# A change to a kernel

A Trainium2 kernel in raw Bass for eight cores. Each change is traced through the code before it is run; then its result is given, and at the end why.

## The inputs

From the reference program:

~~~python
kernel_name = 'mk_xattn_ffn_d4_seqx_r8_1b7636'
~~~

The reference program's inputs, by name, type and shape, before any split over the cores:

~~~text
x: float32 [8, 128, 128]
ctx_1024: float32 [8, 128, 128]
L0_xattn_in_proj_w: float32 [384, 128]
L0_xattn_in_proj_b: float32 [384]
L0_xattn_out_w: float32 [128, 128]
L0_xattn_out_b: float32 [128]
L0_ffn_ln_gamma: float32 [128]
L0_ffn_ln_beta: float32 [128]
L0_ffn_abel_w: float32 [128, 128]
L0_ffn_abel_b: float32 [128]
L0_ffn_moe_gate_w: float32 [128, 8]
L0_ffn_moe_gate_b: float32 [8]
L0_ffn_ew1: float32 [8, 128, 256]
L0_ffn_eb1: float32 [8, 256]
L0_ffn_ew2: float32 [8, 256, 128]
L0_ffn_eb2: float32 [8, 128]
L0_ffn_gens: float32 [3, 128, 128]
L0_ffn_gc_w: float32 [256, 1]
L0_ffn_gc_b: float32 [1]
L1_xattn_Wq: float32 [128, 128]
L1_xattn_bq: float32 [128]
L1_xattn_Wk: float32 [128, 128]
L1_xattn_bk: float32 [128]
L1_xattn_Wv: float32 [128, 128]
L1_xattn_bv: float32 [128]
L1_xattn_Wo: float32 [128, 128]
L1_xattn_bo: float32 [128]
L1_xattn_w1: float32 [64, 3]
L1_xattn_b1: float32 [64]
L1_xattn_w2: float32 [64, 64]
L1_xattn_b2: float32 [64]
L1_xattn_w3: float32 [1, 64]
L1_xattn_b3: float32 [1]
L1_ffn_w1: float32 [8, 512, 128]
L1_ffn_w2: float32 [8, 128, 256]
L1_ffn_router_w: float32 [8, 128]
L2_xattn_Wq: float32 [128, 128]
L2_xattn_Wk: float32 [128, 128]
L2_xattn_Wv: float32 [128, 128]
L2_xattn_Wo: float32 [128, 128]
L2_ffn_w_gate: float32 [512, 128]
L2_ffn_w_up: float32 [512, 128]
L2_ffn_w_down: float32 [128, 512]
L3_xattn_Wq: float32 [128, 512]
L3_xattn_Wkv: float32 [128, 1024]
L3_xattn_null_kv: float32 [2, 64]
L3_xattn_ln_q_g: float32 [512]
L3_xattn_ln_q_b: float32 [512]
L3_xattn_ln_out_g: float32 [512]
L3_xattn_ln_out_b: float32 [512]
L3_xattn_Wout: float32 [512, 128]
L3_ffn_gate_w: float32 [128, 8]
L3_ffn_gate_b: float32 [8]
L3_ffn_w1: float32 [8, 128, 512]
L3_ffn_b1: float32 [8, 512]
L3_ffn_w2: float32 [8, 512, 128]
L3_ffn_b2: float32 [8, 128]
~~~

## The kernel

This version passes the check below. Parts that the changes do not touch are left out, as marked.

~~~python
import concourse.bass as bass
from concourse import mybir
from contextlib import ExitStack
CORES = 8
T, D = 128, 128
NH, HD = 16, 8
GR, HG = 4, 4
E = 8
EPS = 1e-5
NEG = -1.0e30
LOG_T_MIN, LOG_T_MAX = -2.302585092994046, 2.302585092994046
LN2 = 0.6931471805599453
LOG_SCALE = -1.5 * LN2
MAGIC = 1.5 * 2.0 ** 23
LH, LD = 8, 64
INNER = LH * LD
BLOCKS = INNER // 128
SQUARINGS = 4
ROOT = 177.0 ** 0.5
X3 = 2.0 / 3.0
X1, X2 = X3 * (1 + ROOT) / 88, X3 * (1 + ROOT) / 352
X4, X5 = (-271 + 29 * ROOT) / (315 * X3), 11 * (-1 + ROOT) / (1260 * X3)
X6, X7 = 11 * (-9 + ROOT) / (5040 * X3), (89 - ROOT) / (5040 * X3 ** 2)
Y2 = (857 - 58 * ROOT) / 630
CONST_COLS = dict(ident=128, iota8=8, mask4=4, ind16=16, causal_q=128, causal_k=128)
PARAM_COLS = dict(
# ... lines 27 to 33 left out
LOADS = [("l0_wq", "l0_bv"), ("l0_wo", "gc_b"), ("l1_wq", "l1_gate"), ("l2_wq", "null_v"), ("l2_wg", "l2_wd"),
         ("l3_wq", "l3_b2")]
ROW_COLS = dict(l0_bo=128, l1_bo=128, abel_b=128)
MOE_W = [(256, 256, 2), (512, 256, 0), (512, 512, 4)]
EXPERTS_PER_LOAD = 2
def places(cols):
    at, out = 0, {}
    for name, width in cols.items():
        out[name] = (at, width)
        at += width
    return out, at
CONST_AT, CONST_N = places(CONST_COLS)
PARAM_AT, PARAM_N = places(PARAM_COLS)
ROW_AT, ROW_N = places(ROW_COLS)
def build(nc, x_in, ctx_in, gens_in, consts_in, params_in, rows_in, moe0_in, moe1_in, moe2_in, out):
    fp32, bf16, u32 = mybir.dt.float32, mybir.dt.bfloat16, mybir.dt.uint32
    ALU, ACT, AX = mybir.AluOpType, mybir.ActivationFunctionType, mybir.AxisListType
    moe_in = [moe0_in, moe1_in, moe2_in]
    HG_SCALE = HD ** -0.5
    ctx = ExitStack()
    with ctx:
        def sb(name, shape, dt=fp32):
            return ctx.enter_context(nc.sbuf_tensor(name, shape, dt))
        def sem(name):
            return ctx.enter_context(nc.semaphore(name))
# ... lines 59 to 67 left out
        def experts_of(tile, m):
            return tile[:].rearrange("p (e n) -> p e n", n=sum(MOE_W[m]))
        def expert(m, e):
            if m == 2 and e >= E // 2:
                return experts_of(moe0, 2)[:, e - E // 2]
            return experts_of([moe0, moe1, moe2][m], m)[:, e]
# ... lines 74 to 77 left out
        def const(name):
            at, n = CONST_AT[name]
            return consts[:, at:at + n]
        def par(name, lo=0, n=None):
            at, width = PARAM_AT[name]
            return params[:, at + lo:at + (width if n is None else lo + n)]
        def row(name, lo=0, n=None):
            at, width = ROW_AT[name]
            return rows[:, at + lo:at + (width if n is None else lo + n)]
# ... lines 87 to 100 left out
        V = sb("V", [T, 3, D])
# ... lines 102 to 106 left out
        def head_columns(half, first):
            at = half * 8 * 128 + first
            return Vz[:, at:at + 8 * (128 + HD)].rearrange("p (h s) -> p h s", s=128 + HD)[:, :, 0:HD]
# ... lines 110 to 113 left out
        F = sb("F", [128, 3, NH])
# ... lines 115 to 133 left out
        RING = 4
# ... lines 135 to 161 left out
        km = sb("km", [128, 5, BLOCKS])
        blocks = lambda a: a.rearrange("p (j n) -> p j n", j=BLOCKS)
        qe, o3, qs, qeT, EkT, Ek, Bd = [late[:, INNER * k:INNER * (k + 1)] for k in range(3, 10)]
        qeT, EkT, Bd = blocks(qeT), blocks(EkT), blocks(Bd)
        nullpart = blocks(late[:, 10 * INNER:10 * INNER + BLOCKS * LD])
        qg = late[:, 0:2 * INNER].rearrange("p (k n) -> p k n", k=2)
        gwo, V3 = blocks(wr[:, 0]), wr[:, 1]
        Bs = gjunk[:].rearrange("p k (s n) -> p (k s) n", n=LD)
# ... lines 170 to 177 left out
        bank = [ctx.enter_context(nc.psum_tensor(f"bank{i}", [128, 512], fp32)) for i in range(8)]
# ... lines 179 to 183 left out
        ones_made, vz_made, caus_made, bd_made, ident_made, gamma_made, gwo_made = [sem(n) for n in (
            "ones_made", "vz_made", "caus_made", "bd_made", "ident_made", "gamma_made", "gwo_made")]
        dchain, pchain = sem("dchain"), sem("pchain")
        x_ready, mv_ready, xn_ready, xnT_ps, xnT_ready = [sem(n) for n in (
            "x_ready", "mv_ready", "xn_ready", "xnT_ps", "xnT_ready")]
        kv_ps, k_ready, km_ready, v_ready = [sem(n) for n in ("kv_ps", "k_ready", "km_ready", "v_ready")]
        q_ps, q_ready, s_ps, max_ready, st_ps, exp_ready, av_done, oT_ready, out_ps = [
            sem(n) for n in ("q_ps", "q_ready", "s_ps", "max_ready", "st_ps", "exp_ready", "av_done",
                             "oT_ready", "out_ps")]
        vz_ready, tanh_gate = sem("vz_ready"), sem("tanh_gate")
        negF_ready, w1_made, stat_ready, stat_half, feat_ready, mlp_ps, mlp_ready, logt_ready, tinv_ready, ein_ready = [sem(n) for n in (
            "negF_ready", "w1_made", "stat_ready", "stat_half", "feat_ready", "mlp_ps", "mlp_ready", "logt_ready", "tinv_ready", "ein_ready")]
        gen_ps, gen2_ready, lift_ready, mid_ready, pw_ready, sq_ps, sq_ready = [sem(n) for n in (
            "gen_ps", "gen2_ready", "lift_ready", "mid_ready", "pw_ready", "sq_ps", "sq_ready")]
        turn_ready = sem("turn_ready")
        high_summed, low_summed = sem("high_summed"), sem("low_summed")
        head_exp_ready, rstd_ps, rstd_row_ready, q_scaled = [sem(n) for n in (
            "head_exp_ready", "rstd_ps", "rstd_row_ready", "q_scaled")]
        centred_ready, late_ready = sem("centred_ready"), sem("late_ready")
        wgt_ready, wT_ps, wT_ready, bias_ps = [sem(n) for n in ("wgt_ready", "wT_ps", "wT_ready", "bias_ps")]
        acc_done = [sem(f"acc_done{m}") for m in range(3)]
        veps_ready, rstd_ready, ve3_ready, rs3_ready, neghalf_made = [sem(n) for n in (
            "veps_ready", "rstd_ready", "ve3_ready", "rs3_ready", "neghalf_made")]
        lg_ps, gap_ready, gap_done = sem("lg_ps"), sem("gap_ready"), sem("gap_done")
        up_ps, h_ready, down_ps = [[sem(f"{n}{m}") for m in range(3)]
                                               for n in ("up_ps", "h_ready", "down_ps")]
        abel_ps, abel_ready, xres_ready, y_ready, yT_ps, yT_ready, r_ps, gz_ready, tanh_ready = [sem(n) for n in (
            "abel_ps", "abel_ready", "xres_ready", "y_ready", "yT_ps", "yT_ready", "r_ps", "gz_ready",
            "tanh_ready")]
        wabs_ready, wtot_ps, wsc_ready, wq_ready = [sem(n) for n in ("wabs_ready", "wtot_ps", "wsc_ready", "wq_ready")]
        xq_ready, xqT_ps, xqT_ready, asc_ready, gu_ps, gate_ready, hq_ready, hqT_ps, hqT_ready, dn_ps = [sem(n) for n in (
            "xq_ready", "xqT_ps", "xqT_ready", "asc_ready", "gu_ps", "gate_ready", "hq_ready", "hqT_ps", "hqT_ready", "dn_ps")]
        kT3_ps, kmax_ready, ekT_ready, ek_ps, ek_ready, v3_ps, v3_ready, ctx_ps, bd_ready, null_ready, null_made = [
            sem(n) for n in ("kT3_ps", "kmax_ready", "ekT_ready", "ek_ps", "ek_ready", "v3_ps", "v3_ready", "ctx_ps",
                             "bd_ready", "null_ready", "null_made")]
        lno_ps, lno_ready, q3_ps, qs_ready, qe_ready, qeT_ps, qeT_ready, o3_ps, o3_ready, o3T_ps, o3T_ready, y3_ps = [sem(n) for n in (
            "lno_ps", "lno_ready", "q3_ps", "qs_ready", "qe_ready", "qeT_ps", "qeT_ready", "o3_ps", "o3_ready", "o3T_ps", "o3T_ready", "y3_ps")]
        block = ctx.enter_context(nc.Block())
        HALVES = [slice(0, INNER // 2), slice(INNER // 2, INNER)]
        HEAD_HALVES = [slice(0, LH // 2), slice(LH // 2, LH)]
        QET_BANKS, O3_BANKS, O3T_BANKS = [1, 0], [2, 4], [3, 1]
        SCALED = 2.0 ** -SQUARINGS
        FOURTH = X2 * SCALED ** 4
        idt6 = ident.unsqueeze(1).broadcast_to([128, 6, 128])
        def flat(a):
            return a.rearrange("p a g n -> p (a g) n")
        TURN = {0: 1, 1: 2, 2: 3, 3: 4, 4: 5, 6: 6, 7: 7}
        CHUNKS = [w2 // 128 for _, w2, _ in MOE_W]
        S_BANKS = [[0, 1, 2, 5], [0, 1, 2, 3], [0, 1, 2, 3]]
        UP_RING = [[0, 1], [0, 1, 5, 3], [0, 1, 2, 3]]
        DOWN_BANKS = [[2, 3, 2, 3, 2, 3, 2, 7], [6, 7, 2], [6, 7]]
        up_at = lambda m, e: bank[UP_RING[m][e % len(UP_RING[m])]]
        down_at = lambda m, e: bank[DOWN_BANKS[m][e % len(DOWN_BANKS[m])]][:, 0:D]
        AV_BANKS = [[2, 5], [2, 3], [1, 2]]
        av_at = lambda K, half: bank[AV_BANKS[K][half]][:, 0:T]
        OUT_BANKS = [3, 5, 5]
        out_of = lambda K: bank[OUT_BANKS[K]][:, 0:D]
        ST_BANKS = [[3, 4, 0, 1], [7, 5, 4, 0], [6, 7, 5, 4]]
        RSTD_BANKS = {2: 0, 3: 6, 4: 5, 7: 6}
        RSTD_ROWS = {2: 1, 3: 2, 4: 3, 7: 4}
        LAG = [2, 3, 2]
        LATE = 6
        @block.sync
        def _(sp):
            def load_params(n):
                first, last = LOADS[n]
                lo, hi = PARAM_AT[first][0], sum(PARAM_AT[last])
                sp.dma_start(params[:, lo:hi], params_in[:, lo:hi]).then_inc(params_loaded[n], 16)
            def load_experts(m):
                for i in range(E // EXPERTS_PER_LOAD):
                    e = slice(EXPERTS_PER_LOAD * i, EXPERTS_PER_LOAD * (i + 1))
                    place, to = experts_of([moe0, moe1, moe2][m], m), e
                    if m == 2 and i >= E // EXPERTS_PER_LOAD // 2:
                        sp.wait_ge(down_ps[0], E)
                        place, to = experts_of(moe0, 2), slice(e.start - E // 2, e.stop - E // 2)
                    sp.dma_start(place[:, to, :], moe_in[m][:, e, :]).then_inc(moe_loaded[m][i], 16)
# ... lines 260 to 279 left out
        def _(pool):
            steps = [0]
            def link(ins):
                steps[0] += 1
                ins.then_inc(pchain, 1)
                pool.wait_ge(pchain, steps[0])
            def deviation(n):
                pool.wait_ge(veps_ready, n + 1 if n < 6 else n)
                nc.gpsimd.tensor_tensor(rstd[:, n:n + 1], veps[:, n:n + 1], neghalf[:], ALU.pow).then_inc(rstd_ready, 1)
            def deviation3(k):
                pool.wait_ge(ve3_ready, k + 1)
                nc.gpsimd.tensor_tensor(rs3[:, k:k + 1], ve3[:, k:k + 1], neghalf[:], ALU.pow).then_inc(rs3_ready, 1)
            nc.gpsimd.memset(ones[:], 1.0).then_inc(ones_made, 1)
            nc.gpsimd.memset(neghalf[:], -0.5).then_inc(neghalf_made, 1)
            nc.gpsimd.memset(log_gain[:], -LN2 - LOG_SCALE).then_inc(ones_made, 1)
            nc.gpsimd.memset(Vz[:], 0.0).then_inc(vz_made, 1)
            pool.wait_ge(vz_made, 1)
            for half in range(2):
                nc.gpsimd.memset(head_columns(half, 64 * (1 - half)), 1.0).then_inc(vz_made, 1)
            def value_columns(K):
                pool.wait_ge(v_ready, K + 1)
                if K:
                    pool.wait_ge(av_done, 2 * K)
                for half in range(2):
                    last = nc.gpsimd.tensor_copy(head_columns(half, 64 * half),
                                                 V[:, K, 64 * half:64 * half + 64].rearrange("p (h d) -> p h d", d=HD))
                last.then_inc(vz_ready, 1)
            def head_keys(K):
                pool.wait_ge(k_ready, K + 1)
                pool.wait_ge(st_ps, GR * K)
                in_group(Km[:], kT[:, K]).then_inc(km_ready, 1)
            def in_group(dst, src):
                return nc.gpsimd.tensor_tensor(dst.rearrange("p (s t) -> p s t", s=HG), src.unsqueeze(1).broadcast_to([D, HG, T]),
                                               const("mask4").unsqueeze(2).broadcast_to([D, HG, T]), ALU.mult)
            def weight_quant(k):
                w = par(("l2_wg", "l2_wu", "l2_wd")[k])
                link(nc.gpsimd.tensor_scalar(wr[:, 0], w, wsc[:, 1, k:k + 1], MAGIC, ALU.mult, ALU.add))
                link(nc.gpsimd.tensor_scalar(wr[:, 1], wr[:, 0], MAGIC, 1.0, ALU.subtract, ALU.min))
                nc.gpsimd.tensor_scalar(wq[:, k, :], wr[:, 1], -1.0, None, ALU.max).then_inc(wq_ready, 1)
                pool.wait_ge(wq_ready, k + 1)
            pool.wait_ge(neghalf_made, 1)
            deviation(0)
            pool.wait_ge(consts_loaded, 16)
            pool.wait_ge(gens_loaded, 16)
            link(nc.gpsimd.tensor_scalar(flat(scaled), flat(gen), X5 / X4 * SCALED, 0.0, ALU.mult, ALU.add))
            link(nc.gpsimd.tensor_tensor(flat(high), flat(scaled), idt6, ALU.add))
            value_columns(0)
            pool.wait_ge(gen2_ready, 2)
            link(nc.gpsimd.tensor_scalar(flat(scaled), flat(gen2), X6 / X4 * SCALED ** 2, 0.0, ALU.mult, ALU.add))
            link(nc.gpsimd.tensor_tensor(flat(high), flat(scaled), flat(high), ALU.add))
            nc.gpsimd.tensor_scalar(flat(scaled), flat(gen), SCALED, 0.0, ALU.mult, ALU.add).then_inc(high_summed, 1)
            pool.wait_ge(high_summed, 1)
            link(nc.gpsimd.tensor_tensor(flat(pw), flat(scaled), idt6, ALU.add))
            link(nc.gpsimd.tensor_scalar(flat(scaled), flat(gen2), Y2 * SCALED ** 2, 0.0, ALU.mult, ALU.add))
            nc.gpsimd.tensor_tensor(flat(pw), flat(scaled), flat(pw), ALU.add).then_inc(low_summed, 1)
            pool.wait_ge(params_loaded[1], 16)
            nc.gpsimd.tensor_scalar(gammac[:], par("ln_gamma"), (1.0 + EPS) ** -0.5, None, ALU.mult).then_inc(gamma_made, 1)
            deviation(1)
            pool.wait_ge(mv_ready, 1)
            pool.wait_ge(x_ready, 1)
            link(nc.gpsimd.tensor_tensor(rstd[:, 8:9], veps[:, 8:9], neghalf[:], ALU.pow))
            link(nc.gpsimd.tensor_scalar(xres[:, 0], x[:], mv[:, 1, 0:1], rstd[:, 8:9], ALU.subtract, ALU.mult))
            link(nc.gpsimd.tensor_tensor(xres[:, 1], xres[:, 0], x[:], ALU.add))
            value_columns(1)
            pool.wait_ge(abel_ready, 1)
            nc.gpsimd.tensor_scalar(abel[:, 1], abel[:, 0], 0.5, None, ALU.mult).then_inc(xres_ready, 1)
            pool.wait_ge(xres_ready, 1)
            nc.gpsimd.tensor_tensor(xres[:, 2], xres[:, 1], abel[:, 1], ALU.add).then_inc(xres_ready, 1)
            pool.wait_ge(masks_loaded, 16)
            nc.gpsimd.tensor_copy(causq[:], const("causal_q"))
            nc.gpsimd.tensor_copy(causk[:], const("causal_k")).then_inc(caus_made, 1)
            head_keys(1)
            pool.wait_ge(params_loaded[2], 16)
            for a, gain in enumerate((1.0 / (T * T), -1.0 / T, 1.0 / ((T - 1) * T))):
                nc.gpsimd.tensor_scalar(w1f[:, a], par("t_w1", 64 * a, 64), gain, None, ALU.mult).then_inc(w1_made, 1)
            nc.gpsimd.tensor_scalar(bqs[:], par("l1_bq"), HG_SCALE, None, ALU.mult).then_inc(w1_made, 1)
            deviation(2)
            pool.wait_ge(sq_ready, SQUARINGS + 2)
            nc.gpsimd.memset(Bd, 0.0).then_inc(bd_made, 1)
            pool.wait_ge(null_ready, 1)
            nc.gpsimd.tensor_tensor(nullpart, km[:, 3].unsqueeze(2).broadcast_to([128, BLOCKS, LD]),
                                    par("null_v").unsqueeze(1).broadcast_to([128, BLOCKS, LD]), ALU.mult).then_inc(null_made, 1)
            deviation(3)
            value_columns(2)
            head_keys(2)
            deviation(4)
            pool.wait_ge(q_ready, 3)
            pool.wait_ge(wsc_ready, 1)
            weight_quant(0)
            weight_quant(1)
            deviation(5)
            weight_quant(2)
            pool.wait_ge(params_loaded[5], 16)
            nc.gpsimd.tensor_tensor(gwo, par("l3_wo").rearrange("p (j d) -> p j d", j=BLOCKS),
                                    par("lno_g").unsqueeze(2).broadcast_to([128, BLOCKS, D]), ALU.mult).then_inc(gwo_made, 1)
            deviation3(0)
            deviation3(1)
            deviation(7)
        @block.scalar
        def _(act):
            copy = lambda dst, src: nc.scalar.activation(dst, src, ACT.Copy)
            def norm_turned(n):
                act.wait_ge(xnT_ps, TURN[n])
                src = bank[4][:, xnT_at]
                if n in (3, 7):
                    copy(rstd_row[:], src).then_inc(centred_ready, 1)
                else:
                    copy(xnT[:, n], src).then_inc(xnT_ready, 1)
            def keys_values(K, ps):
                act.wait_ge(kv_ps, K + 1)
# ... lines 390 to 393 left out
                if K == 2:
                    copy(kT[:, K], bank[ps][:, 0:128]).then_inc(k_ready, 1)
                elif K == 1:
                    nc.scalar.activation(kT[:, K], bank[ps][:, 0:128], ACT.Identity, bias=par(f"l{K}_bk"),
# ... lines 398 to 402 left out
            def values_copied(K, ps):
                copy(V[:, K], bank[ps][:, 128:256]).then_inc(v_ready, 1)
            def attention(K):
                if K != 1:
# ... lines 407 to 410 left out
                if K:
                    act.wait_ge(rstd_ps, RSTD_ROWS[2 * K])
                    copy(rstd_row[:], bank[RSTD_BANKS[2 * K]][:, 0:T]).then_inc(rstd_row_ready, 1)
                else:
                    act.wait_ge(q_ps, 1)
                if K == 1:
# ... lines 417 to 439 left out
                    act.wait_ge(ones_made, 2)
                    act.wait_ge(st_ps, 2 * GR)
                    nc.scalar.activation(tinv[:], logt[:], ACT.Exp, scale=-1.0, bias=log_gain[:]).then_inc(tinv_ready, 1)
                    act.wait_ge(tinv_ready, 1)
                    for h in range(HG):
                        nc.scalar.activation(Ex[:, T * h:T * (h + 1)], bank[ST_BANKS[1][0]][:, T * h:T * (h + 1)], ACT.Exp,
                                             scale=tinv[:, h:h + 1]).then_inc(head_exp_ready, 1)
                    for r in range(1, GR):
                        cols = slice(HG * T * r, HG * T * (r + 1))
                        act.wait_ge(ein_ready, r)
                        last = nc.scalar.activation(Ex[:, cols], Ein[:, cols], ACT.Exp)
                        last.then_inc(exp_ready, 2 if r == 1 else 1)
                else:
                    if K == 0:
                        nc.scalar.activation(qT[:, 0], src, ACT.Identity, bias=par("l0_bq")).then_inc(q_ready, 1)
                        values_copied(0, 3)
                        for a in range(2):
                            act.wait_ge(gen_ps, a + 1)
                            copy(gen2[:, a], bank[6 + a][:, 0:384].rearrange("p (g n) -> p g n", g=3)).then_inc(gen2_ready, 1)
                    for r in range(GR):
                        act.wait_ge(st_ps, GR * K + r + 1)
                        if K and r == 0:
                            act.wait_ge(av_done, 2 * K)
                        nc.scalar.activation(Ex[:, HG * T * r:HG * T * (r + 1)], bank[ST_BANKS[K][r]][:], ACT.Exp,
                                             scale=HG_SCALE).then_inc(exp_ready, 1)
                    if K == 0:
                        act.preload_act_table(ACT.Gelu)
            def squared_half(k, a):
                act.wait_ge(sq_ps, 2 * k + a + 1)
                return copy(pws[(k + 1) % 2][:, a], bank[6 + a][:, 0:384].rearrange("p (g n) -> p g n", g=3))
            def linear_keys():
                act.wait_ge(kmax_ready, 3)
                for j in range(BLOCKS):
                    nc.scalar.activation(EkT[:, j], bank[6][:, T * j:T * (j + 1)], ACT.Exp, bias=km[:, 1, j:j + 1],
                                         accum_out=km[:, 2, j:j + 1])
                nc.scalar.activation(km[:, 3], km[:, 0], ACT.Exp).then_inc(ekT_ready, 1)
            def experts(m):
                if m:
                    norm_turned([1, 3, 7][m])
                def router():
                    act.wait_ge(gap_ready, m + 1)
                    if m == 1:
                        nc.scalar.activation(pr[:], lg[:, 1], ACT.Exp, bias=sm[:, 1, 0:1],
                                             accum_out=sm[:, 1, 1:2]).then_inc(gap_done, 1)
                    else:
                        nc.scalar.activation(sm[:, m, 1:2], sm[:, m, 0:1], ACT.Tanh, scale=0.5).then_inc(gap_done, 1)
                if m == 0:
                    router()
                    act.wait_ge(abel_ps, 1)
                    nc.scalar.activation(abel[:, 0], bank[5][:, 0:128], ACT.Gelu).then_inc(abel_ready, 1)
                for e in range(E):
                    if m != 1 and e == 3:
                        act.wait_ge(wT_ps, 1 if m == 0 else 2)
                        if m == 0:
                            copy(late_wgt[:], bank[4][:, 0:2 * T])
                        copy(wT[:], bank[4][0:E, oT_at]).then_inc(wT_ready, 1)
                    src = up_at(m, e)
                    act.wait_ge(up_ps[m], e + 1)
                    if e >= RING:
                        act.wait_ge(down_ps[m], e - RING + 1)
                    if m == 1:
                        nc.scalar.activation(hg[:, e % RING], src[:, 0:256], ACT.Tanh, scale=0.5).then_inc(tanh_gate, 1)
                    else:
                        bias_at = sum(MOE_W[m][:2])
                        for c in range(CHUNKS[m]):
                            last = nc.scalar.activation(hs[:, e % RING, 128 * c:128 * (c + 1)], src[:, 128 * c:128 * (c + 1)],
                                                        ACT.Gelu, bias=expert(m, e)[:, bias_at + c:bias_at + c + 1])
                        last.then_inc(h_ready[m], 1)
                    if m == 0 and e == 0:
                        squared_half(1, 0).then_inc(turn_ready, 1)
                    if m == 0 and e == 1:
                        squared_half(1, 1).then_inc(sq_ready, 1)
                    if m and e == 0:
                        router()
                    if m == 1 and 2 <= e < 5:
                        act.wait_ge(params_loaded[4], 16)
                        nc.scalar.activation([qs, qe, o3][e - 2], par(("l2_wg", "l2_wu", "l2_wd")[e - 2]), ACT.Abs,
                                             accum_out=wabs[:, e - 2:e - 1]).then_inc(wabs_ready, 1)
                if m == 0:
                    act.wait_ge(yT_ps, 1)
                    copy(yT[:], bank[4][:, xnT_at]).then_inc(yT_ready, 1)
                    act.wait_ge(gz_ready, 2)
                    nc.scalar.activation(gz[:, 3:4], gz[:, 2:3], ACT.Tanh).then_inc(tanh_ready, 1)
                    act.preload_act_table(ACT.Exp)
            def bit_ffn():
                act.preload_act_table(ACT.Silu)
                act.wait_ge(gu_ps, 1)
                act.wait_ge(asc_ready, 1)
                for c in HALVES:
                    nc.scalar.activation(hgate[:, c], bank[0][:, c], ACT.Silu, scale=asc[:, 4:5]).then_inc(gate_ready, 1)
                act.preload_act_table(ACT.Exp)
            def linear_attention():
                norm_turned(6)
                act.wait_ge(lno_ps, 1)
                copy(lno, bank[6][:, 0:256].rearrange("p (k n) -> p k n", k=2)).then_inc(lno_ready, 1)
                for i, c in enumerate(HALVES):
                    act.wait_ge(qs_ready, i + 1)
                    nc.scalar.activation(qe[:, c], qs[:, c], ACT.Exp).then_inc(qe_ready, 1)
                for i, c in enumerate(HALVES):
                    act.wait_ge(qeT_ps, i + 1)
                    copy(qeT.rearrange("p j t -> p (j t)")[:, c], bank[QET_BANKS[i]][:, c]).then_inc(qeT_ready, 1)
                for i, c in enumerate(HALVES):
                    act.wait_ge(o3T_ps, i + 1)
                    copy(o3T.rearrange("p j t -> p (j t)")[:, c], bank[O3T_BANKS[i]][:, c]).then_inc(o3T_ready, 1)
                act.preload_act_table(ACT.Gelu)
            act.preload_act_table(ACT.Exp)
# ... lines 546 to 549 left out
            experts(0)
            act.wait_ge(v3_ps, 1)
            copy(V3, bank[7][:]).then_inc(v3_ready, 1)
            attention(1)
            experts(1)
# ... lines 555 to 559 left out
        def _(dve):
            steps = [0]
            def link(ins):
                steps[0] += 1
                ins.then_inc(dchain, 1)
                dve.wait_ge(dchain, steps[0])
            def signal(ins):
                steps[0] += 1
                ins.then_inc(dchain, 1)
                return steps[0]
            mask = const("mask4").unsqueeze(2).broadcast_to([128, HG, T])
            def layer_norm(n):
                src = out_of(n // 2) if n in (1, 3, 5) else x[:]
                link(nc.vector.bn_stats(bn[:], src))
                link(nc.vector.bn_aggr(mv[:, n], bn[:]))
                if n == 6:
                    nc.vector.tensor_scalar(xn[:, n], x[:], mv[:, n, 0:1], None, ALU.subtract).then_inc(xn_ready, 1)
                    link(nc.vector.tensor_scalar(ve3[:, 2:3], mv[:, n, 1:2], EPS, EPS, ALU.add, ALU.mult))
                    return
                shift = EPS ** 2 / (1.0 + EPS) if n == 1 else EPS
                nc.vector.tensor_scalar(veps[:, n:n + 1], mv[:, n, 1:2], shift, None, ALU.add).then_inc(veps_ready, 1)
                if n == 1:
                    nc.vector.tensor_scalar(veps[:, 8:9], mv[:, 1, 1:2], EPS, None, ALU.add).then_inc(mv_ready, 1)
                    residual(0)
                    series_sum(1)
                if n in (2, 3, 4, 5, 7):
                    nc.vector.tensor_scalar(xn[:, n], src, mv[:, n, 0:1], None, ALU.subtract).then_inc(xn_ready, 1)
                    if n == 3:
                        residual(1)
                    if n in (3, 7):
                        dve.wait_ge(rstd_ps, RSTD_ROWS[n])
                        dve.wait_ge(centred_ready, 1 if n == 3 else 2)
                        nc.vector.tensor_tensor(xnT[:, n], rstd_row[:], bank[RSTD_BANKS[n]][:, 0:T],
                                                ALU.mult).then_inc(xnT_ready, 1)
                    return
                dve.wait_ge(rstd_ready, n + 1 if n < 6 else n)
                nc.vector.tensor_scalar(xn[:, n], src, mv[:, n, 0:1], rstd[:, n:n + 1], ALU.subtract,
                                        ALU.mult).then_inc(xn_ready, 1)
            def series_fourth():
                dve.wait_ge(gens_loaded, 16)
                dve.wait_ge(gen2_ready, 2)
                nc.vector.scalar_tensor_tensor(flat(lift), flat(gen), X1 / (X2 * SCALED), flat(gen2), ALU.mult,
                                               ALU.add).then_inc(lift_ready, 1)
            def halves(ps):
                return [(a, bank[ps + a][:, 0:384].rearrange("p (g n) -> p g n", g=3)) for a in range(2)]
            def series_eighth():
                dve.wait_ge(gen_ps, 3)
                dve.wait_ge(high_summed, 1)
                for a, fourth in halves(6):
                    nc.vector.scalar_tensor_tensor(mid[:, a], gen2[:, a], X3 * SCALED ** 2 / FOURTH, fourth, ALU.mult, ALU.add)
                    last = nc.vector.scalar_tensor_tensor(high[:, a], fourth, X7 / X4 * FOURTH, high[:, a], ALU.mult, ALU.add)
                last.then_inc(mid_ready, 1)
            def series_sum(a):
                dve.wait_ge(gen_ps, 4 + a)
                dve.wait_ge(low_summed, 1)
                nc.vector.scalar_tensor_tensor(pw[:, a], bank[6 + a][:, 0:384].rearrange("p (g n) -> p g n", g=3), X4 * FOURTH,
                                               pw[:, a], ALU.mult, ALU.add).then_inc(pw_ready, 1)
# ... lines 617 to 629 left out
            def rotation_step(k):
                dve.wait_ge(sq_ps, 2 * SQUARINGS + k)
                nc.vector.tensor_copy([rot23, rot][k][:, 0:D], bank[6][:, 0:128]).then_inc(sq_ready, 1)
                if k == 1:
                    dve.wait_ge(sq_ready, SQUARINGS + 2)
                    nc.vector.scalar_tensor_tensor(gjunk[:, 1], rot[:, 0:D], 1.0, par("gc_m"), ALU.mult, ALU.mult,
                                                   accum_out=rot[:, D:D + 1]).then_inc(sq_ready, 1)
# ... lines 637 to 676 left out
            def residual(K):
                sums[0] += 1
                nc.vector.tensor_copy(x[:], out_of(K)).then_inc(x_ready, 1)
            def link_x(ins):
                sums[0] += 1
                ins.then_inc(x_ready, 1)
                dve.wait_ge(x_ready, sums[0])
            sums = [0]
            def masked_keys():
                dve.wait_ge(params_loaded[0], 16)
                dve.wait_ge(k_ready, 1)
                nc.vector.tensor_tensor(Km[:].rearrange("p (s t) -> p s t", s=HG), kT[:, 0].unsqueeze(1).broadcast_to([D, HG, T]),
                                        mask, ALU.mult).then_inc(km_ready, 1)
            def statistics():
                def squares(first, end):
                    dve.wait_ge(stat_half, 1) if end == NH - 2 else dve.wait_ge(stat_ready, (end - 1) // HG + 1)
                    for h in range(first, end):
                        e = Ein[:, T * h:T * (h + 1)]
                        last = nc.vector.scalar_tensor_tensor(Ex[:, T * h:T * (h + 1)], e, 1.0, e, ALU.mult, ALU.mult,
                                                              accum_out=zsum[:, 1, h:h + 1])
                    return last
# ... lines 698 to 700 left out
                def maxima(r):
                    dve.wait_ge(s_ps, GR + r + 1)
                    nc.vector.tensor_reduce(negF[:, HG * r:HG * (r + 1)], bank[S_BANKS[1][r]][:].rearrange("p (s t) -> p s t", t=T),
                                            AX.X, ALU.max, negate=True).then_inc(negF_ready, 1)
# ... lines 705 to 719 left out
                linear_sums()
                dve.wait_ge(ek_ps, 1)
                nc.vector.tensor_copy(Ek, bank[6][:]).then_inc(ek_ready, 1)
                dve.wait_ge(mlp_ps, 3)
                nc.vector.tensor_scalar(logt[:], bank[3][:, 0:NH], LOG_T_MIN, LOG_T_MAX, ALU.max,
                                        ALU.min).then_inc(logt_ready, 1)
                dve.wait_ge(tinv_ready, 1)
                for r in range(1, GR):
                    dve.wait_ge(st_ps, GR + r + 1)
                    nc.vector.tensor_tensor(Ein[:, HG * T * r:HG * T * (r + 1)].rearrange("p (s t) -> p s t", s=HG),
                                            bank[ST_BANKS[1][r]][:].rearrange("p (s t) -> p s t", s=HG),
                                            tinv[:, HG * r:HG * (r + 1)].unsqueeze(2).broadcast_to([128, HG, T]),
                                            ALU.mult).then_inc(ein_ready, 1)
                linear_context()
            def linear_key_maxima():
                dve.wait_ge(kT3_ps, 1)
                dve.wait_ge(params_loaded[3], 16)
                nc.vector.tensor_reduce(km[:, 0], bank[6][:].rearrange("p (j t) -> p j t", j=BLOCKS), AX.X,
                                        ALU.max).then_inc(kmax_ready, 1)
            def linear_key_shift():
                dve.wait_ge(kmax_ready, 1)
                link(nc.vector.tensor_tensor(km[:, 0], km[:, 0], par("null_k"), ALU.max))
                nc.vector.tensor_scalar(km[:, 1], km[:, 0], -1.0, None, ALU.mult).then_inc(kmax_ready, 1)
                dve.wait_ge(kmax_ready, 2)
                nc.vector.tensor_tensor(km[:, 0], par("null_k"), km[:, 1], ALU.add).then_inc(kmax_ready, 1)
            def linear_sums():
                dve.wait_ge(ekT_ready, 1)
                link(nc.vector.tensor_tensor(km[:, 2], km[:, 2], km[:, 3], ALU.add))
                link(nc.vector.reciprocal(km[:, 4], km[:, 2]))
                nc.vector.tensor_scalar(km[:, 4], km[:, 4], 8.0, None, ALU.mult).then_inc(null_ready, 1)
            def linear_context():
                dve.wait_ge(ctx_ps, 1)
                dve.wait_ge(null_made, 1)
                dve.wait_ge(bd_made, 1)
                for s in range(2):
                    rr = slice(64 * s, 64 * s + 64)
                    last = nc.vector.tensor_tensor(Bs[rr], bank[6][rr].rearrange("p (j e) -> p j e", j=BLOCKS)[:, :, rr],
                                                   nullpart[rr], ALU.add)
                link(last)
                for s in range(2):
                    rr = slice(64 * s, 64 * s + 64)
                    last = nc.vector.tensor_tensor(Bd[rr, :, rr], Bs[rr],
                                                   km[rr, 4].unsqueeze(2).broadcast_to([64, BLOCKS, LD]), ALU.mult)
                last.then_inc(bd_ready, 1)
            def experts(m):
                layer_norm([1, 3, 7][m])
                if m == 0:
                    dve.wait_ge(xnT_ps, TURN[1])
                    dve.wait_ge(gamma_made, 1)
                    nc.vector.tensor_scalar(xnT[:, 1], bank[4][:, xnT_at], gammac[:], par("ln_beta"), ALU.mult,
                                            ALU.add).then_inc(xnT_ready, 1)
                gate_scores(m)
                lag = LAG[1]
                if m == 1:
                    for t in range(2):
                        gated_first(t)
# ... lines 776 to 835 left out
            def gated_first(t):
                src = up_at(1, t)
                dve.wait_ge(tanh_gate, t + 1)
                if t >= RING:
                    dve.wait_ge(down_ps[1], t - RING + 1)
                gates[t] = signal(nc.vector.scalar_tensor_tensor(hg[:, t % RING], hg[:, t % RING], 1.0, src[:, 0:256], ALU.add,
                                                                 ALU.mult))
            def gated(t):
                dve.wait_ge(dchain, gates[t])
                nc.vector.tensor_tensor(hs[:, t % RING, 0:256], up_at(1, t)[:, 256:512], hg[:, t % RING], ALU.mult)\
                    .then_inc(h_ready[1], 1)
            gates = {}
            def gate_scores(m):
                dve.wait_ge(lg_ps, m + 1)
                src = bank[4][:, lg_at]
                s = sm[:, m]
                if m == 1:
                    link(nc.vector.tensor_copy(lg[:, 1], src))
                    nc.vector.tensor_reduce(s[:, 0:1], lg[:, 1], AX.X, ALU.max, negate=True).then_inc(gap_ready, 1)
                else:
                    link(nc.vector.tensor_tensor(lg[:, m], src, par("l0_gate_b" if m == 0 else "l3_gate_b"), ALU.add))
                    link(nc.vector.max(mx[:, m], lg[:, m]))
                    nc.vector.tensor_tensor(s[:, 0:1], mx[:, m, 1:2], mx[:, m, 0:1], ALU.subtract).then_inc(gap_ready, 1)
            def top_softmax(m, first, second):
                weights, inverse, total = lg[:, m], sm[:, m, 2:3], sm[:, m, 1:2]
                dve.wait_ge(gap_done, m + 1)
                inverted = signal(nc.vector.reciprocal(inverse, total))
                first()
                dve.wait_ge(dchain, inverted)
                halved = signal(nc.vector.tensor_scalar(weights, pr[:], inverse, 0.5, ALU.mult, ALU.mult))
                second()
                dve.wait_ge(dchain, halved)
                link(nc.vector.max(mx[:, m], weights))
# ... lines 869 to 888 left out
            def wgt_step(ins, m):
                ins.then_inc(wgt_ready, 1)
                dve.wait_ge(wgt_ready, m + 1)
            def weight_scales():
                dve.wait_ge(wtot_ps, 1)
                link(nc.vector.tensor_scalar(wsc[:, 0], bank[4][:, 0:3], 1.0 / (D * 512), 1e-5, ALU.mult, ALU.max))
                nc.vector.reciprocal(wsc[:, 1], wsc[:, 0]).then_inc(wsc_ready, 1)
            def quant_scales(sc, guard):
                link(nc.vector.tensor_scalar(sc[:, 1:2], sc[:, 0:1], guard, 1.0 / 127.0, ALU.max, ALU.mult))
                link(nc.vector.reciprocal(sc[:, 2:3], sc[:, 1:2]))
# ... lines 899 to 931 left out
            def linear_attention():
# ... lines 933 to 960 left out
                for i, h in enumerate(HEAD_HALVES):
                    dve.wait_ge(o3_ps, i + 1)
                    nc.vector.tensor_tensor(heads(o3)[:, h], heads(bank[O3_BANKS[i]][:])[:, h],
                                            qh[:, 2, h].unsqueeze(2).broadcast_to([T, LH // 2, LD]), ALU.mult).then_inc(o3_ready, 1)
                dve.wait_ge(o3_ready, 2)
                link(nc.vector.bn_stats(bn3[:, 1], o3))
# ... lines 967 to 986 left out
        def _(pe):
            mm = nc.tensor.matmul
            def keys_values(K, ps):
                wk, wv = par(f"l{K}_wk"), par(f"l{K}_wv")
                if K == 0:
                    pe.wait_ge(ctx_loaded, 16)
                    pe.wait_ge(params_loaded[0], 16)
                mm(bank[ps][:, 0:128], wk, ctxT[:], start=True, stop=True)
                mm(bank[ps][:, 128:256], ctxT[:], wv, start=True, stop=True).then_inc(kv_ps, 1)
            def turn_norm(n):
                pe.wait_ge(xn_ready, n + 1)
                nc.tensor.transpose(bank[4][:, xnT_at], xn[:, n], ident).then_inc(xnT_ps, 1)
            def scale_row(n):
                pe.wait_ge(rstd_ready, n + 1 if n < 6 else n)
                mm(bank[RSTD_BANKS[n]][:, 0:T], rstd[:, n:n + 1].broadcast_to([T, D]), ident, start=True,
                   stop=True).then_inc(rstd_ps, 1)
            def attention(K):
# ... lines 1004 to 1020 left out
                def scores(r):
                    rr = slice(32 * r, 32 * r + 32)
                    dst = bank[S_BANKS[K][r]]
                    mm(dst[:], qT[rr, K // 2], Km[rr], start=K < 2, stop=True).then_inc(s_ps, 1)
                def scores_turned(*groups):
                    for s in range(HG):
                        cols = slice(T * s, T * (s + 1))
                        for r in groups:
                            rr = slice(32 * r, 32 * r + 32)
                            mm(bank[ST_BANKS[K][r]][:, cols], Km[rr, cols], qT[rr, K // 2], start=K < 2 and s == 0,
                               stop=True, skip_group_check=True)
                def less_maxima(r):
                    if K == 1:
                        pe.wait_ge(negF_ready, r + 1)
                    else:
                        pe.wait_ge(max_ready, GR * (K // 2) + r + 1)
                    dst = bank[ST_BANKS[K][r]]
                    for s in range(HG):
                        h = HG * r + s
                        shift, unit = (negF[:, h:h + 1], ident) if K == 1 else (negmb[:, K // 2, h:h + 1], identb[:])
                        last = mm(dst[:, T * s:T * (s + 1)], shift.broadcast_to([T, T]), unit,
                                  start=False, stop=True, skip_group_check=True)
                    last.then_inc(st_ps, 1)
# ... lines 1044 to 1058 left out
                if K == 1:
                    for r in range(GR):
                        scores(r)
                    scores_turned(0, 1, 2)
                    pe.wait_ge(ekT_ready, 1)
                    for j in range(BLOCKS):
                        last = nc.tensor.transpose(bank[6][:, 128 * j:128 * (j + 1)], EkT[:, j], ident)
                    last.then_inc(ek_ps, 1)
                    less_maxima(0)
                    pe.wait_ge(stat_ready, 1)
# ... lines 1069 to 1088 left out
                    mm(bank[3][:, 0:NH], par("t_w3")[0:64], tmlp[:, 1], start=False, stop=True).then_inc(mlp_ps, 1)
                    pe.wait_ge(ek_ready, 1)
                    pe.wait_ge(v3_ready, 1)
                    for j in range(BLOCKS):
                        cols = slice(128 * j, 128 * (j + 1))
                        last = mm(bank[6][:, cols], Ek[:, cols], V3[:, cols], start=True, stop=True)
                    last.then_inc(ctx_ps, 1)
                    for r in range(GR):
                        values(r)
# ... lines 1098 to 1144 left out
            def causal(r):
                mm(bank[S_BANKS[2][r]][:], identb[:], causq[:].unsqueeze(1).broadcast_to([128, HG, T]), start=True, stop=False)
            def causal_turned(r):
                mm(bank[ST_BANKS[2][r]][:], identb[:], causk[:].unsqueeze(1).broadcast_to([128, HG, T]), start=True, stop=True)
            def keep_clock(n, ps=7):
                for _ in range(n):
                    mm(bank[ps][:, 0:128], ones[:], ones[:], start=True, stop=True)
            def linear_keys():
                pe.wait_ge(params_loaded[3], 16)
                for j in range(BLOCKS):
                    last = mm(bank[6][:, T * j:T * (j + 1)], par("l3_wk", 128 * j, 128), ctxT[:], start=True, stop=True)
                last.then_inc(kT3_ps, 1)
            def linear_values():
                pe.wait_ge(params_loaded[3], 16)
                mm(bank[7][:], ctxT[:], par("l3_wv"), start=True, stop=True).then_inc(v3_ps, 1)
            def product_half(left, right, ps, a):
                for k in range(3):
                    last = mm(bank[ps + a][:, 128 * k:128 * k + 128], left[:, 1 - a, k, :], right[:, a, k, :], start=True,
                              stop=True)
                return last
            def product(left, right, ps):
                product_half(left, right, ps, 0)
                return product_half(left, right, ps, 1)
# ... lines 1168 to 1181 left out
            def turned(k):
                pe.wait_ge(turn_ready, k)
                for i in range(3):
                    last = nc.tensor.transpose(bank[7][:, 128 * i:128 * (i + 1)], pws[(k + 1) % 2][:, 0, i, :], ident)
                last.then_inc(sq_ps, 1)
            def rotation_step(k):
                pe.wait_ge(sq_ready, SQUARINGS + k)
                mm(bank[6][:, 0:128], pw[:, 1, 1 - k, :], pw[:, 0, 2, :] if k == 0 else rot23[:], start=True,
                   stop=True).then_inc(sq_ps, 1)
            def experts(m):
                n = [1, 3, 7][m]
                turn_norm(n)
                if m:
                    scale_row(n)
                    keep_clock(1)
                else:
                    squaring(0, (1,))
                pe.wait_ge(xnT_ready, TURN[n])
                w1 = MOE_W[m][0]
                def router():
                    mm(bank[4][:, lg_at], xnT[:, n], par(["l0_gate", "l1_gate", "l3_gate"][m]), start=True,
                       stop=True).then_inc(lg_ps, 1)
                if m == 0:
                    router()
                    mm(bank[5][:, 0:128], ones[0:1, 0:T], row("abel_b"), start=True, stop=False)
                    mm(bank[5][:, 0:128], xnT[:, n], par("abel_w"), start=False, stop=True).then_inc(abel_ps, 1)
                def up(e):
                    ring = len(UP_RING[m])
                    if e % EXPERTS_PER_LOAD == 0:
                        pe.wait_ge(moe_loaded[m][e // EXPERTS_PER_LOAD], 16)
                    if e >= ring:
                        pe.wait_ge(h_ready[m], e - ring + 1)
                    for c in range(w1 // 128):
                        cols = slice(128 * c, 128 * (c + 1))
                        last = mm(up_at(m, e)[:, cols], expert(m, e)[:, cols], xnT[:, n], start=True, stop=True)
                    last.then_inc(up_ps[m], 1)
# ... lines 1218 to 1231 left out
                def router_turned():
                    pe.wait_ge(wgt_ready, m + 1)
                    if m == 0:
                        pe.wait_ge(abel_ready, 1)
                        for i in range(2):
                            mm(bank[4][:, T * i:T * (i + 1)], wgt[:, 0, LATE + i:LATE + i + 1].broadcast_to([T, D]), ident,
                               start=True, stop=True)
                    nc.tensor.transpose(bank[4][0:E, oT_at], wgt[:, m], ident).then_inc(wT_ps, 1)
                def second_biases():
                    pe.wait_ge(wT_ready, 1 if m == 0 else 2)
                    mm(bank[5][:, 0:D], wT[:], par("l0_b2" if m == 0 else "l3_b2")[0:E], start=True, stop=True).then_inc(bias_ps, 1)
# ... lines 1243 to 1291 left out
            def linear_attention():
# ... lines 1293 to 1298 left out
                pe.wait_ge(gwo_made, 1)
                for j in range(BLOCKS):
                    mm(bank[6][:, 0:128], par("lno_b", j, 1).broadcast_to([128, T]), par("l3_wo", 128 * j, 128),
                       start=j == 0, stop=j == BLOCKS - 1)
                for j in range(BLOCKS):
                    last = mm(bank[6][:, 128:256], ones[:], gwo[:, j], start=j == 0, stop=j == BLOCKS - 1, skip_group_check=True)
                last.then_inc(lno_ps, 1)
                keep_clock(9)
                for j in range(BLOCKS):
                    cols = slice(128 * j, 128 * (j + 1))
                    pe.wait_ge(qe_ready, j // 2 + 1)
                    turned = nc.tensor.transpose(bank[QET_BANKS[j // 2]][:, cols], qe[:, cols], ident)
                    if j % 2:
                        turned.then_inc(qeT_ps, 1)
                keep_clock(1)
                pe.wait_ge(bd_ready, 1)
                for j in range(BLOCKS):
                    pe.wait_ge(qeT_ready, j // 2 + 1)
                    last = mm(bank[O3_BANKS[j // 2]][:, 128 * j:128 * (j + 1)], qeT[:, j], Bd[:, j], start=True, stop=True)
                    if j % 2:
                        last.then_inc(o3_ps, 1)
                keep_clock(1)
                for j in range(BLOCKS):
                    cols = slice(128 * j, 128 * (j + 1))
                    pe.wait_ge(o3_ready, j // 2 + 1)
                    turned = nc.tensor.transpose(bank[O3T_BANKS[j // 2]][:, cols], o3[:, cols], ident)
                    if j % 2:
                        turned.then_inc(o3T_ps, 1)
                keep_clock(1)
                for j in range(BLOCKS):
                    pe.wait_ge(o3T_ready, j // 2 + 1)
                    last = mm(bank[5][:, 0:128], o3T[:, j], gwo[:, j], start=j == 0, stop=j == BLOCKS - 1)
                last.then_inc(y3_ps, 1)
            pe.wait_ge(ones_made, 1)
# ... lines 1333 to 1360 left out
def kernel(**inputs):
# ... lines 1362 to 1365 left out
    def col(v):
        v = np.reshape(v, (-1,))
        if v.shape[0] < 128:
            v = np.concatenate([v, np.zeros((128 - v.shape[0],), v.dtype)])
        return np.reshape(v, (-1, 128)).T
    def wide(v, k=128):
        return np.broadcast_to(np.reshape(v, (1, -1)), (k, v.size))
    def pad(a):
        return np.concatenate([a, np.zeros((128 - a.shape[0], a.shape[1]), a.dtype)])
    def chunks(a):
        return np.concatenate(np.split(a, a.shape[0] // 128), axis=1)
# ... lines 1377 to 1414 left out
    def first(w1):
        return w1.transpose(1, 0, 2)
    def second(w2):
        e, h, d = w2.shape
        return w2.reshape(e, h // 128, 128, d).transpose(2, 0, 1, 3).reshape(128, e, h // 128 * d)
    def first_bias(b1):
        return b1.reshape(b1.shape[0], -1, 128).transpose(2, 0, 1)
# ... lines 1422 to 1432 left out
    args = [nc.dram_tensor(k, a.shape, mybir.dt.from_np(a.dtype), kind="ExternalInput").ap() for k, a in in_maps[0].items()]
    args.append(nc.dram_tensor("out", (T, D), mybir.dt.float32, kind="ExternalOutput").ap())
# ... lines 1435 to 1438 left out
~~~

## The check

Each version is built for the chip and then run in the instruction-level simulator with its race detector on. The run must end, and the outputs must be finite and agree with the reference within bounds. A version can fail by a data race, a semaphore race, a deadlock, NaN or inf, wrong values, a read of memory that it has not written, or a refusal by the build. The simulator fills memory that was never written with NaN and refuses most reads of bytes that still belong to an earlier tile.

## Change 1, to the kernel above

~~~diff
--- before.py
+++ after.py
@@ -213,8 +213,8 @@
         wabs_ready, wtot_ps, wsc_ready, wq_ready = [sem(n) for n in ("wabs_ready", "wtot_ps", "wsc_ready", "wq_ready")]
         xq_ready, xqT_ps, xqT_ready, asc_ready, gu_ps, gate_ready, hq_ready, hqT_ps, hqT_ready, dn_ps = [sem(n) for n in (
             "xq_ready", "xqT_ps", "xqT_ready", "asc_ready", "gu_ps", "gate_ready", "hq_ready", "hqT_ps", "hqT_ready", "dn_ps")]
-        kT3_ps, kmax_ready, ekT_ready, ek_ps, ek_ready, v3_ps, v3_ready, ctx_ps, bd_ready, null_ready, null_made = [
-            sem(n) for n in ("kT3_ps", "kmax_ready", "ekT_ready", "ek_ps", "ek_ready", "v3_ps", "v3_ready", "ctx_ps",
+        kT3_ps, kmax_ready, ekT_ready, ek_ps, ek_ready, v3_ps, v3_ready, ctx_ps, ctx_copied, bd_ready, null_ready, null_made = [
+            sem(n) for n in ("kT3_ps", "kmax_ready", "ekT_ready", "ek_ps", "ek_ready", "v3_ps", "v3_ready", "ctx_ps", "ctx_copied",
                              "bd_ready", "null_ready", "null_made")]
         lno_ps, lno_ready, q3_ps, qs_ready, qe_ready, qeT_ps, qeT_ready, o3_ps, o3_ready, o3T_ps, o3T_ready, y3_ps = [sem(n) for n in (
             "lno_ps", "lno_ready", "q3_ps", "qs_ready", "qe_ready", "qeT_ps", "qeT_ready", "o3_ps", "o3_ready", "o3T_ps", "o3T_ready", "y3_ps")]
@@ -317,6 +317,16 @@
                 link(nc.gpsimd.tensor_scalar(wr[:, 1], wr[:, 0], MAGIC, 1.0, ALU.subtract, ALU.min))
                 nc.gpsimd.tensor_scalar(wq[:, k, :], wr[:, 1], -1.0, None, ALU.max).then_inc(wq_ready, 1)
                 pool.wait_ge(wq_ready, k + 1)
+            def linear_context():
+                pool.wait_ge(ctx_copied, 2)
+                pool.wait_ge(null_made, 1)
+                pool.wait_ge(bd_made, 1)
+                link(nc.gpsimd.tensor_tensor(Bs, Bs, nullpart, ALU.add))
+                for s in range(2):
+                    rr = slice(64 * s, 64 * s + 64)
+                    nc.gpsimd.tensor_tensor(Bd[rr, :, rr], Bs[rr], km[rr, 4].unsqueeze(2).broadcast_to([64, BLOCKS, LD]),
+                                            ALU.mult).then_inc(bd_ready, 1)
+                pool.wait_ge(bd_ready, 2)
             pool.wait_ge(neghalf_made, 1)
             deviation(0)
             pool.wait_ge(consts_loaded, 16)
@@ -362,6 +372,7 @@
             deviation(3)
             value_columns(2)
             head_keys(2)
+            linear_context()
             deviation(4)
             pool.wait_ge(q_ready, 3)
             pool.wait_ge(wsc_ready, 1)
@@ -449,6 +460,10 @@
                         act.wait_ge(ein_ready, r)
                         last = nc.scalar.activation(Ex[:, cols], Ein[:, cols], ACT.Exp)
                         last.then_inc(exp_ready, 2 if r == 1 else 1)
+                    act.wait_ge(ctx_ps, 1)
+                    for s in range(2):
+                        rr = slice(64 * s, 64 * s + 64)
+                        copy(Bs[rr], bank[6][rr].rearrange("p (j e) -> p j e", j=BLOCKS)[:, :, rr]).then_inc(ctx_copied, 1)
                 else:
                     if K == 0:
                         nc.scalar.activation(qT[:, 0], src, ACT.Identity, bias=par("l0_bq")).then_inc(q_ready, 1)
@@ -730,7 +745,6 @@
                                             bank[ST_BANKS[1][r]][:].rearrange("p (s t) -> p s t", s=HG),
                                             tinv[:, HG * r:HG * (r + 1)].unsqueeze(2).broadcast_to([128, HG, T]),
                                             ALU.mult).then_inc(ein_ready, 1)
-                linear_context()
             def linear_key_maxima():
                 dve.wait_ge(kT3_ps, 1)
                 dve.wait_ge(params_loaded[3], 16)
@@ -747,20 +761,6 @@
                 link(nc.vector.tensor_tensor(km[:, 2], km[:, 2], km[:, 3], ALU.add))
                 link(nc.vector.reciprocal(km[:, 4], km[:, 2]))
                 nc.vector.tensor_scalar(km[:, 4], km[:, 4], 8.0, None, ALU.mult).then_inc(null_ready, 1)
-            def linear_context():
-                dve.wait_ge(ctx_ps, 1)
-                dve.wait_ge(null_made, 1)
-                dve.wait_ge(bd_made, 1)
-                for s in range(2):
-                    rr = slice(64 * s, 64 * s + 64)
-                    last = nc.vector.tensor_tensor(Bs[rr], bank[6][rr].rearrange("p (j e) -> p j e", j=BLOCKS)[:, :, rr],
-                                                   nullpart[rr], ALU.add)
-                link(last)
-                for s in range(2):
-                    rr = slice(64 * s, 64 * s + 64)
-                    last = nc.vector.tensor_tensor(Bd[rr, :, rr], Bs[rr],
-                                                   km[rr, 4].unsqueeze(2).broadcast_to([64, BLOCKS, LD]), ALU.mult)
-                last.then_inc(bd_ready, 1)
             def experts(m):
                 layer_norm([1, 3, 7][m])
                 if m == 0:
@@ -1192,6 +1192,8 @@
                 n = [1, 3, 7][m]
                 turn_norm(n)
                 if m:
+                    if m == 1:
+                        pe.wait_ge(ctx_copied, 2)
                     scale_row(n)
                     keep_clock(1)
                 else:
@@ -1311,7 +1313,7 @@
                     if j % 2:
                         turned.then_inc(qeT_ps, 1)
                 keep_clock(1)
-                pe.wait_ge(bd_ready, 1)
+                pe.wait_ge(bd_ready, 2)
                 for j in range(BLOCKS):
                     pe.wait_ge(qeT_ready, j // 2 + 1)
                     last = mm(bank[O3_BANKS[j // 2]][:, 128 * j:128 * (j + 1)], qeT[:, j], Bd[:, j], start=True, stop=True)
~~~

### Trace

1. The hunks in order.
 - Semaphores: `ctx_copied` is added to both the name tuple and the string list, in the same position.
 - Pool: a new `linear_context()` works on `Bs` (gjunk), `nullpart` (late), `km[:, 4]` and `Bd`, and uses `ctx_copied`, `null_made`, `bd_made`, `pchain` and `bd_ready`. It is called after `head_keys(2)` and before `deviation(4)`.
 - ACT: the tail of attention(1) gains a wait on `ctx_ps` and two copies from bank 6 into `Bs`.
 - DVE: the call and the body of `linear_context` are removed.
 - PE: `experts(1)` waits `ctx_copied >= 2` before `scale_row(3)`, and the linear attention waits `bd_ready >= 2` where it waited 1.

2. Names. The tuple reads `ctx_ps, ctx_copied, bd_ready, null_ready, null_made` and the strings read "ctx_ps", "ctx_copied", "bd_ready", "null_ready", "null_made". Twelve targets meet twelve values. The printed semaphore lists come to about 125 plus the load semaphores, against the 256 on the core, of which some are reserved, so one more fits.

3. Shapes. T = 128, LD = 64, BLOCKS = 512 // 128 = 4.
 - For s = 0, rr = 0:64, and `bank[6][rr]` viewed as [64, 4, 128] and sliced `[:, :, rr]` gives [64, 4, 64]. `Bs[rr]` is [64, 4, 64].
 - For s = 1, rr = 64:128 takes partitions and columns 64 to 127 of each block, the same diagonal half the old DVE code took.
 - On Pool, `Bs + nullpart` is [128, 4, 64] on all three operands, and `Bd[rr, :, rr]` is [64, 4, 64] against a broadcast of km. The two halves match the old arithmetic.

4. Does Pool touch PSUM? The Trainium skill's PSUM page says GpSimd has no access to it. The new Pool operands are gjunk, late and km slices, all SBUF. Bank 6 is read only by ACT, which may read PSUM and write SBUF as fp32. Legal.

5. Is bank 6 complete when ACT reads it? PE issues four matmuls into bank 6, and the last carries `.then_inc(ctx_ps, 1)`. Matmuls complete in program order, and ACT waits `ctx_ps >= 1`. The earlier DVE read of bank 6, `nc.vector.tensor_copy(Ek, bank[6][:]).then_inc(ek_ready, 1)`, precedes those matmuls through `pe.wait_ge(ek_ready, 1)`. No two engines meet there.

6. Can PE overwrite bank 6 before ACT has copied it?
 - The first printed later user is `scale_row(3)`, with `RSTD_BANKS = {2: 0, 3: 6, ...}`. The new wait on `ctx_copied >= 2` stands just before it.
 - After ctx, `AV_BANKS[1]` is [2, 3] and `OUT_BANKS[1]` is 5, while `turn_norm(3)` writes bank 4.
 - `DOWN_BANKS[1]` and `ST_BANKS[2]` use bank 6, but later in PE's stream than that wait.
 - Parts of PE's attention are left out; a hidden bank 6 write there cannot be judged. In the printed code the read is guarded.

7. The copies' order with older gjunk contents. `rotation_step(1)` on DVE writes `gjunk[:, 1]`. ACT reaches the copies after `act.wait_ge(ein_ready, 3)`. The `ein_ready` increments come from DVE instructions late in statistics. ACT's stage-0 end also waits `gz_ready >= 2`, which places the rotation steps earlier. VectorE is a strict FIFO, so the later increments cover that older write, provided the rotation is issued before statistics. The printed waits agree with that.

8. `Bs` now lives longer, from the end of ACT's attention(1) until Pool's call after `head_keys(2)`. Could another writer enter gjunk? The only printed non-Bs use is `rotation_step`, from the rotation stage. Stage-1 scratch on ACT goes to `qs`, `qe`, `o3`, which are slots 5, 3 and 4 of late. nullpart starts at slot 10 and Bd is slot 9, so neither is hit. `wr[:, 0]` and `wr[:, 1]` are written by `weight_quant`, after the new call. Lines 637 to 676 of DVE are left out, so an unseen gjunk writer is not excluded.

9. The Pool chain.
 - `ctx_copied` goes 0, 1, 2 from ACT only, and Pool waits for 2.
 - `null_made` and `bd_made` are both 1 from Pool's own earlier instructions, and waiting on them meets the skill's warning that consecutive Pool instructions are not a barrier.
 - The addition goes through `link`, so `pchain` is waited before Bs is reread. km[:, 4] is the last write of `linear_sums` and carries `null_ready`; Pool waited for it before nullpart.
 - Each Bd product adds 1 to `bd_ready`, giving 1 and 2; the wait at 2 closes both. PE waits for exactly 2.

10. Deadlock.
 - ACT needs `ctx_ps`; PE needs `ek_ready` (DVE, before its ein loop) and `v3_ready` (ACT, before attention(1)). PE issues ctx before `values(r)`, so it does not first need anything after ACT's copies.
 - PE in experts(1) needs ACT's copies, which need nothing from experts(1).
 - Pool reaches the call after `deviation(3)`, `value_columns(2)` and `head_keys(2)`. The last waits `k_ready >= 3` and `st_ps >= 8`, as before. `ctx_copied` comes from ACT's attention(1) tail, which depends on no later Pool step. `deviation(4)` follows without a cycle.

11. Cross-engine waits lost with the DVE block: `ctx_ps`, `null_made` and `bd_made`. Would DVE later overwrite Ek, V3, km, or late slots 9 and 10? No printed DVE line does between there and the linear attention. PE's later signals from values and the output projection, which DVE needs for layer_norm(3), are issued after ctx and so also cover it. For Bs, DVE no longer touches it. Step 7's FIFO point was the only cross-engine edge newly needed there.

12. Weighing. Shapes, legality, counts and cycles close. The riskiest new access is ACT's read of bank 6 against PE's `scale_row(3)`, closed by `pe.wait_ge(ctx_copied, 2)`. Next comes the longer life of Bs in gjunk, where no conflicting printed writer appears. The remaining doubt is in left-out attention and DVE lines. The forecast is a pass.

Verdict before the run: it passes the check (chance of passing: 84 in 100).

### Result

The version passed the check. It also gave the right result on a Trainium2 chip.

## Why change 1 passed

A near version failed with a data race:

~~~text
PsumBankConflict: PSUM bank conflict (core 0): PE WRITE(bank6) and the earlier Activation READ(bank6) both use PSUM bank 6, partitions 0-31, and nothing orders them: the earlier instruction is Activation instruction #75 and engine PE is only synchronized with Activation instructions through #74.
Prior Instruction I-334 : ACT Activation wait:S[ctx_ps]>=1 out=[dt.float32@gjunk_set:[[256, 64], [1, 256]]] in=[dt.float32@bank6_set:[[512, 64], [128, 4], [1, 64]], 0, 1, 0] func=ActivationFunctionType.Copy  update:S[ctx_copied]++1
[cut]
~~~

From that version to this one:

~~~diff
--- before.py
+++ after.py
@@ -1193,4 +1193,6 @@
                 turn_norm(n)
                 if m:
+                    if m == 1:
+                        pe.wait_ge(ctx_copied, 2)
                     scale_row(n)
                     keep_clock(1)
~~~

The weakest place is bank 6. The reads of bank 6 moved from VectorE, where they fed an addition, to copies on ScalarE, and PE's next printed write there is `scale_row(3)`, because `RSTD_BANKS` maps 3 to 6. In the old kernel DVE read bank 6 in `linear_context()` before it issued `layer_norm(3)`. PE's `turn_norm(3)` waits for `xn_ready` from that later DVE instruction, so the in-order VectorE queue also covered the bank 6 read. Once ACT reads instead, `xn_ready` says nothing about ACT's copies. In this version `pe.wait_ge(ctx_copied, 2)` stands before `scale_row(n)`, and each of the two copies adds 1.

The near version lacks only those two lines. Its message names the ACT read I-334, which waits for `ctx_ps` and increments `ctx_copied`, against a PE write of bank 6, with PE synchronized only through Activation #74. The PE write is likely `scale_row(3)`; the message gives it no id. The deciding rule is in the PSUM skill page and the message: two engines on one bank and quadrant must be ordered.

The rest also holds. Pool waits for `ctx_copied` at 2, links the sum in `Bs`, and raises `bd_ready` to the 2 that PE awaits.

The trace in hindsight. The forecast was right. Step 6 decided it: it named `scale_row(3)` on bank 6 and the wait at 2 in front of it. One sentence is false as written: step 11 calls step 7's point the only cross-engine edge newly needed for `Bs`, but ScalarE now writes `Bs` and Pool reads it, so the edge through `ctx_copied` is new too; step 9 had covered it, so the verdict stands. Step 11 also did not say what had protected the bank 6 read before, namely the DVE queue followed by `xn_ready`. Steps 6, 7 and 8 left doubts on left-out lines of attention and of the DVE block: a hidden bank 6 write, the issue order of the rotation, or another `gjunk` writer. The simulator pass settles them for the simulator, and the chip gave the right result.

To carry over. When a PSUM read moves to another engine, find which semaphore the bank's next writer waits on, and check that its count can be reached only after the new reader's read, and not only after the old reader's later work.
